# A change to a kernel

A Trainium2 kernel in Tile for eight cores. Each change is traced through the code before it is run; then its result is given, and at the end why.

## The inputs

From the reference program:

~~~python
kernel_name = 'mk_flamingo_gated_d1_seqx_r4_a90fb8'
~~~

The reference program's inputs, by name, type and shape, before any split over the cores:

~~~text
x: bfloat16 [2, 1024, 256]
ctx_1024: bfloat16 [2, 77, 256]
g_xattn: bfloat16 [1]
g_ffn: bfloat16 [1]
L0_xattn_Wq: bfloat16 [256, 256]
L0_xattn_bq: bfloat16 [256]
L0_xattn_Wk: bfloat16 [256, 256]
L0_xattn_bk: bfloat16 [256]
L0_xattn_Wv: bfloat16 [256, 256]
L0_xattn_bv: bfloat16 [256]
L0_xattn_Wo: bfloat16 [256, 256]
L0_xattn_bo: bfloat16 [256]
L0_ffn_Wg: bfloat16 [256, 8]
L0_ffn_W1: bfloat16 [8, 256, 512]
L0_ffn_W2: bfloat16 [8, 256, 512]
L0_ffn_W3: bfloat16 [8, 512, 256]
~~~

## The kernel

This version passes the check below.

~~~python
import concourse.bass as bass
from concourse import dve_ops, mybir
from concourse.libnrt import PhysicalAddress, get_dma_mask_from_physical, logical_to_physical_core_id
from concourse.kernels.custom_comms.operand import DstId, remote_transfer
F32, F16, BF, I32 = mybir.dt.float32, mybir.dt.float16, mybir.dt.bfloat16, mybir.dt.int32
ACT = mybir.ActivationFunctionType
ALU = mybir.AluOpType
AX = mybir.AxisListType
PE, AC, DV, PL = mybir.EngineType.PE, mybir.EngineType.Activation, mybir.EngineType.DVE, mybir.EngineType.Pool
def input_shard_spec():
    return {
        "x": ("core_a", ("core_b", "hbm"), None),
        "ctx_1024": ("core_a", None, None),
    }
def phys(lg, parity):
    return logical_to_physical_core_id(lg, parity, trn_type="TRN2")
def kernel(tc, ins, outs):
    nc = tc.nc
    out = outs[0]
    x, ctx = ins["x"], ins["ctx_1024"]
    S, SP = 77, 80
    I = lambda n: ins["L0_" + n]
    mm = nc.tensor.matmul
    TK = [slice(0, 128), slice(128, 256)]
    ENG = {PE, AC, DV, PL}
    with (
        tc.sbuf_pool(name="sb", bufs=1) as sb,
        tc.sbuf_pool(name="wk", bufs=2) as wk,
        tc.psum_pool(name="pa", bufs=1) as psa,
    ):
        def T(shape, dt, name):
            return sb.tile(shape, dt, name=name)
        acc = psa.tile([128, 512], F32, name="acc")
        py2 = [psa.tile([128, 2, 256], F32, name=f"py{i}") for i in range(2)]
        x_sb, ctx_sb = T([128, 2, 256], BF, "x_sb"), T([S, 256], BF, "ctx_sb")
        Wk, Wv, Wq, Wo = (T([128, 2, 256], BF, n) for n in ("Wk_", "Wv_", "Wq_", "Wo_"))
        Wg = T([128, 2, 9], BF, "Wg_")
        bqk, bvo, gts = T([4, 128], BF, "bqk"), T([128, 2, 256], BF, "bvo"), T([128, 2], BF, "gts")
        W1, W2, W3 = T([128, 8, 2, 512], BF, "W1_"), T([128, 8, 2, 512], BF, "W2_"), T([128, 8, 4, 256], BF, "W3_")
        idh, tri, ones, wz = (T([128, 128], F16, n) for n in ("idh", "tri", "ones", "wz"))
        hm8, hm = T([128, 8], F16, "hm8"), T([128, 8, SP], F16, "hm")
        ioti, iotr = T([128, 256], I32, "ioti"), T([128, 256], F16, "iotr")
        iotpi, iotp = T([128, 4], I32, "iotpi"), T([128, 4], F32, "iotp")
        epsc, zero8 = T([128, 1], F32, "epsc"), T([128, 8], F32, "zero8")
        Va = T([S, 16, 17], F16, "Va")
        st, mv, rs = T([128, 4, 6], F32, "st"), T([128, 4, 2], F32, "mv"), T([128, 4], F32, "rs")
        xn, xnT, xTr = T([128, 2, 256], F16, "xn"), T([128, 2, 2, 128], F16, "xnT"), T([128, 2, 2, 128], BF, "xTr")
        qT, cT = T([128, 2, 2, 128], F16, "qT"), T([128, 2, S], F16, "cT")
        bqkT, kt, Kbd = T([128, 4], F32, "bqkT"), T([128, 2, SP], F16, "kt"), T([128, 2, 8, SP], F16, "Kbd")
        nm_, PT = T([128, 2, 16], BF, "nm_"), T([S, 2, 16, 128], F16, "PT")
        x1, yn, tg = T([128, 2, 256], F16, "x1"), T([128, 2, 256], F16, "yn"), T([128, 2], F32, "tg")
        WoT, boT = T([128, 2, 256], BF, "WoT"), T([128, 2, 128], BF, "boT")
        Phi, Plo, ncs, lgX = T([128, 2, 9], F16, "Phi"), T([128, 2, 9], F16, "Plo"), T([128, 8], F32, "ncs"), T([128, 2, 9], F32, "lgX")
        l9, lgt, top = T([128, 2, 9], F32, "l9"), T([128, 2, 8], F32, "lgt"), T([128, 2, 8], F32, "top")
        M, R1 = T([128, 2, 8], F16, "M"), T([128, 2, 8], F32, "R1")
        cnti, basei, cum = T([1, 8], I32, "cnti"), T([1, 8], I32, "basei"), T([128, 8], F32, "cum")
        G, gm, GA = T([128, 2, 8], F32, "G"), T([128, 2, 2], F32, "gm"), T([128, 2, 2], F16, "GA")
        m1, th, hit = T([128, 2, 8], F32, "m1"), T([128, 2], F32, "th"), T([128, 2], F32, "hit")
        wA, wAh = T([128, 2, 2], F32, "wA"), T([128, 2, 2], F16, "wAh")
        gsb, wsb = T([128, 2, 256], F16, "gsb"), T([128, 2, 256], F16, "wsb")
        ypk, ysb = T([128, 2, 768], BF, "ypk"), T([128, 4, 256], BF, "ysb")
        mine = T([128, 2, 256], BF, "mine")
        every = [T([128, 8, 256], BF, f"every{t}") for t in range(2)]
        kc = lambda w: w.rearrange("(c p) n -> p c n", p=128)
        def evac(eng, dst, src):
            if eng == "a":
                nc.scalar.activation(dst, src, ACT.Identity)
            else:
                nc.vector.tensor_copy(dst, src)
        with (
            tc.psum_pool(name="ps", bufs=5) as psp,
            tc.manual_schedule(engines=ENG),
        ):
            def bank():
                return psp.tile([128, 512], F32, tag="b", name="b")
            def dummies(n):
                for _ in range(n):
                    mm(acc[:, 0:128], lhsT=wz[:], rhs=wz[:], start=True, stop=True)
            nc.sync.dma_start(out=x_sb[:], in_=x[0].rearrange("(t p) d -> p t d", t=2))
            nc.scalar.dma_start(out=ctx_sb[:], in_=ctx[0])
            nc.scalar.preload_act_table_set("natural_log_exp_and_others")
            nc.sync.dma_start(out=Wk[:], in_=kc(I("xattn_Wk")[:, :]))
            nc.sync.dma_start(out=Wq[:], in_=kc(I("xattn_Wq")[:, :]))
            nc.gpsimd.dma_start(out=bqk[2:4, :], in_=I("xattn_bk")[:].rearrange("(c p) -> c p", p=128))
            nc.gpsimd.dma_start(out=bqk[0:2, :], in_=I("xattn_bq")[:].rearrange("(c p) -> c p", p=128))
            nc.sync.dma_start(out=Wo[:], in_=kc(I("xattn_Wo")[:, :]))
            nc.sync.dma_start(out=Wv[:], in_=kc(I("xattn_Wv")[:, :]))
            nc.sync.dma_start(out=Wg[:, :, 0:8], in_=kc(I("ffn_Wg")[:, :]))
            for e in range(8):
                nc.sync.dma_start(out=W1[:, e], in_=kc(I("ffn_W1")[e]))
                nc.sync.dma_start(out=W2[:, e], in_=kc(I("ffn_W2")[e]))
                nc.sync.dma_start(out=W3[:, e], in_=kc(I("ffn_W3")[e]))
            nc.vector.memset(wz[:], 0.0)
            nc.vector.memset(ones[:], 1.0)
            nc.vector.memset(hm8[:], 0.25)
            nc.vector.memset(epsc[:], 1e-5)
            nc.vector.memset(zero8[:], 0.0)
            nc.vector.memset(Wg[:, :, 8:9], 1.0 / 256)
            nc.vector.memset(Va[:], 1.0)
            for i in range(2):
                nc.vector.memset(py2[i][:], 0.0)
            nc.gpsimd.affine_select(out=idh[:], in_=ones[:], compare_op=ALU.is_equal, fill=0.0, base=0,
                                    pattern=[[-1, 128]], channel_multiplier=1)
            nc.gpsimd.affine_select(out=hm8[:], in_=hm8[:], compare_op=ALU.is_ge, fill=0.0, base=0,
                                    pattern=[[-16, 8]], channel_multiplier=1)
            nc.gpsimd.affine_select(out=hm8[:], in_=hm8[:], compare_op=ALU.is_ge, fill=0.0, base=15,
                                    pattern=[[16, 8]], channel_multiplier=-1)
            nc.gpsimd.dma_start(out=bvo[:, 1, :], in_=I("xattn_bo")[:].partition_broadcast(128))
            nc.gpsimd.dma_start(out=bvo[:, 0, :], in_=I("xattn_bv")[:].partition_broadcast(128))
            nc.gpsimd.dma_start(out=gts[:, 0:1], in_=ins["g_xattn"][:].partition_broadcast(128))
            nc.gpsimd.dma_start(out=gts[:, 1:2], in_=ins["g_ffn"][:].partition_broadcast(128))
            nc.gpsimd.affine_select(out=tri[:], in_=ones[:], compare_op=ALU.is_ge, fill=0.0, base=0,
                                    pattern=[[1, 128]], channel_multiplier=-1)
            nc.gpsimd.iota(ioti[:], pattern=[[1, 256]], base=1, channel_multiplier=0)
            nc.gpsimd.iota(iotpi[:], pattern=[[128, 4]], base=1, channel_multiplier=1)
            nc.gpsimd.tensor_copy(iotr[:], ioti[:])
            nc.gpsimd.tensor_copy(iotp[:], iotpi[:])
            nc.scalar.activation(hm[:], hm8[:].unsqueeze(2).to_broadcast([128, 8, SP]), ACT.Identity)
            dummies(18)
            def stats(i, src):
                nc.vector.bn_stats(st[:, i, :], src)
                nc.vector.bn_aggr(mv[:, i, :], st[:, i, :])
            def rstd(i):
                nc.scalar.activation(rs[:, i:i + 1], mv[:, i, 1:2], ACT.Ln, bias=epsc[:])
                nc.scalar.activation(rs[:, i:i + 1], rs[:, i:i + 1], ACT.Exp, scale=-0.5)
            def norm(i, src, dst):
                nc.vector.tensor_scalar(dst, src, mv[:, i, 0:1], rs[:, i:i + 1], ALU.subtract, ALU.mult)
            def transp(src):
                p = bank()
                for c in range(2):
                    mm(p[:, c * 128:(c + 1) * 128], lhsT=src[:, c * 128:(c + 1) * 128], rhs=idh[:], start=True, stop=True)
                return p
            def Q_mm(t):
                p = bank()
                for m in range(2):
                    for c in range(2):
                        mm(p[:, m * 128:(m + 1) * 128], lhsT=Wq[:, c, m * 128:(m + 1) * 128], rhs=xnT[:, t, c, :], start=c == 0, stop=c == 1)
                nc.scalar.activation(qT[:, t, 0, :], p[:, 0:128], ACT.Identity, bias=bqkT[:, 0:1])
                nc.vector.tensor_scalar(qT[:, t, 1, :], p[:, 128:256], bqkT[:, 1:2], None, ALU.add)
            def smax(t, g):
                p = bank()
                m, h0 = g // 2, (g % 2) * 4
                mm(p[:, 0:4 * S].rearrange("p (h k) -> p h k", k=S), lhsT=qT[:, t, m, :], rhs=Kbd[:, m, h0:h0 + 4, 0:S], start=True, stop=True)
                nc.vector.tensor_reduce(
                    nm_[:, t, 4 * g:4 * g + 4], p[:, 0:4 * S].rearrange("p (h k) -> p h k", k=S), AX.X, ALU.max, negate=True)
            def probs(t, g):
                p = bank()
                m, h0 = g // 2, (g % 2) * 4
                for j in range(4):
                    h = 4 * g + j
                    sl = slice(j * 128, (j + 1) * 128)
                    mm(p[:S, sl], lhsT=Kbd[:, m, h0 + j, 0:S], rhs=qT[:, t, m, :], start=True, stop=False)
                    mm(p[:S, sl], lhsT=nm_[:, t, h:h + 1].to_broadcast([128, S]), rhs=idh[:], start=False, stop=True)
                nc.scalar.activation(PT[:, t, 4 * g:4 * g + 4, :].rearrange("p h k -> p (h k)"), p[:S, :], ACT.Exp)
            def av_mm(t, g, av):
                for j in range(4):
                    h = 4 * g + j
                    mm(av[:, h * 17:(h + 1) * 17], lhsT=PT[:, t, h, :], rhs=Va[:, h, :], start=True, stop=True)
            def o_part(av):
                av3 = av[:, 0:272].rearrange("p (h d) -> p h d", d=17)
                rc = wk.tile([128, 16], F32, name="rc")
                nc.vector.reciprocal(rc[:], av3[:, :, 16])
                o = wk.tile([128, 256], F16, name="o")
                nc.vector.tensor_tensor(out=o[:].rearrange("p (h d) -> p h d", d=16), in0=av3[:, :, 0:16],
                                        in1=rc[:].unsqueeze(2).to_broadcast([128, 16, 16]), op=ALU.mult)
                return o
            def oT_part(o, eng):
                p = transp(o)
                oT = wk.tile([128, 256], F16, name="oT")
                evac(eng, oT[:], p[:, 0:256])
                return oT
            def logits_mm(oT):
                p = bank()
                for c in range(2):
                    mm(p[:, 0:9], lhsT=boT[:, c, :], rhs=Wg[:, c, :], start=c == 0, stop=False)
                for c in range(2):
                    for i, P in enumerate((Phi, Plo)):
                        mm(p[:, 0:9], lhsT=oT[:, c * 128:(c + 1) * 128], rhs=P[:, c, :], start=False, stop=c == 1 and i == 1)
                return p
            def top2(t, p):
                nc.vector.scalar_tensor_tensor(out=l9[:, t, :], in0=p[:, 0:9], scalar=tg[:, 0:1], in1=lgX[:, t, :], op0=ALU.mult, op1=ALU.add)
                nc.vector.scalar_tensor_tensor(out=lgt[:, t, :], in0=ncs[:], scalar=l9[:, t, 8:9], in1=l9[:, t, 0:8], op0=ALU.mult, op1=ALU.add)
                nc.vector.max(top[:, t, :], lgt[:, t, :])
                nc.vector.tensor_scalar(M[:, t, :], lgt[:, t, :], top[:, t, 1:2], None, ALU.is_ge)
            def x1_mm(oT):
                p = bank()
                mm(p[:, 0:256], lhsT=idh[:], rhs=bvo[:, 1, :], start=True, stop=False)
                for c in range(2):
                    mm(p[:, 0:256], lhsT=oT[:, c * 128:(c + 1) * 128], rhs=Wo[:, c, :], start=False, stop=c == 1)
                return p
            def x1_ev(t, p):
                nc.vector.scalar_tensor_tensor(out=x1[:, t, :], in0=p[:, 0:256], scalar=tg[:, 0:1], in1=x_sb[:, t, :],
                                               op0=ALU.mult, op1=ALU.add)
            stats(0, x_sb[:, 0, :])
            p = bank()
            for c in range(2):
                mm(p[:, c * S:(c + 1) * S], lhsT=ctx_sb[:, c * 128:(c + 1) * 128], rhs=idh[:S, :S], start=True, stop=True)
            nc.vector.tensor_copy(cT[:].rearrange("p c n -> p (c n)"), p[:, 0:2 * S])
            rstd(0)
            stats(1, x_sb[:, 1, :])
            rstd(1)
            norm(0, x_sb[:, 0, :], xn[:, 0, :])
            pxr = [transp(x_sb[:, t, :]) for t in range(2)]
            evac("a", xTr[:, 0].rearrange("p c n -> p (c n)"), pxr[0][:, 0:256])
            pk = bank()
            for m in range(2):
                for c in range(2):
                    mm(pk[:, m * S:(m + 1) * S], lhsT=Wk[:, c, m * 128:(m + 1) * 128], rhs=cT[:, c, :], start=c == 0, stop=c == 1)
            pb = bank()
            mm(pb[:, 0:4], lhsT=bqk[:], rhs=idh[:4, :4], start=True, stop=True)
            nc.vector.tensor_copy(bqkT[:], pb[:, 0:4])
            for m in range(2):
                nc.vector.tensor_scalar(kt[:, m, 0:S], pk[:, m * S:(m + 1) * S], bqkT[:, 2 + m:3 + m], None, ALU.add)
                nc.vector.tensor_tensor(
                    out=Kbd[:, m, :, 0:S],
                    in0=kt[:, m, 0:S].unsqueeze(1).to_broadcast([128, 8, S]),
                    in1=hm[:, :, 0:S], op=ALU.mult)
                if m == 0:
                    norm(1, x_sb[:, 1, :], xn[:, 1, :])
            p = transp(xn[:, 0, :])
            evac("a", xnT[:, 0].rearrange("p c n -> p (c n)"), p[:, 0:256])
            dummies(4)
            Q_mm(0)
            p = transp(xn[:, 1, :])
            evac("a", xnT[:, 1].rearrange("p c n -> p (c n)"), p[:, 0:256])
            evac("a", xTr[:, 1].rearrange("p c n -> p (c n)"), pxr[1][:, 0:256])
            pw = bank()
            for c in range(2):
                for a in range(2):
                    mm(pw[:, c * 256 + a * 128:c * 256 + (a + 1) * 128], lhsT=Wo[:, a, c * 128:(c + 1) * 128], rhs=idh[:], start=True, stop=True)
            smax(0, 0)
            smax(0, 1)
            Q_mm(1)
            evac("a", WoT[:].rearrange("p c n -> p (c n)"), pw[:])
            smax(0, 2)
            probs(0, 0)
            smax(0, 3)
            pv_ = bank()
            for c in range(2):
                mm(pv_[:S, 0:256], lhsT=cT[:, c, :], rhs=Wv[:, c, :], start=c == 0, stop=False)
            mm(pv_[:S, 0:256], lhsT=idh[:S, :S], rhs=bvo[:S, 0, :], start=False, stop=True)
            probs(0, 1)
            nc.scalar.activation(Va[:, :, 0:16], pv_[:S, 0:256].rearrange("p (h d) -> p h d", d=16), ACT.Identity)
            smax(1, 0)
            pr = bank()
            for a in range(2):
                for c in range(2):
                    mm(pr[:, a * 9:(a + 1) * 9], lhsT=WoT[:, c, a * 128:(a + 1) * 128], rhs=Wg[:, c, :], start=c == 0, stop=c == 1)
            for t in range(2):
                for c in range(2):
                    mm(pr[:, 18 + t * 9:27 + t * 9], lhsT=xTr[:, t, c, :], rhs=Wg[:, c, :], start=c == 0, stop=c == 1)
            for c in range(2):
                mm(pr[:, 36:45], lhsT=ones[:], rhs=Wg[:, c, :], start=c == 0, stop=c == 1)
            for c in range(2):
                mm(pr[:, 64 + c * 128:192 + c * 128], lhsT=bvo[:, 1, c * 128:(c + 1) * 128], rhs=idh[:], start=True, stop=True)
            probs(0, 2)
            nc.scalar.activation(Phi[:].rearrange("p a n -> p (a n)"), pr[:, 0:18], ACT.Identity)
            nc.scalar.activation(lgX[:].rearrange("p t n -> p (t n)"), pr[:, 18:36], ACT.Identity)
            nc.scalar.activation(ncs[:], pr[:, 36:44], ACT.Identity, scale=-1.0)
            smax(1, 1)
            probs(0, 3)
            smax(1, 2)
            nc.vector.tensor_scalar(tg[:], gts[:], 30.0, None, ALU.min)
            nc.scalar.activation(tg[:], tg[:], ACT.Exp, scale=2.0)
            smax(1, 3)
            nc.vector.tensor_scalar(tg[:], tg[:], 1.0, None, ALU.add)
            nc.vector.tensor_tensor(out=Plo[:].rearrange("p a n -> p (a n)"), in0=pr[:, 0:18], in1=Phi[:].rearrange("p a n -> p (a n)"), op=ALU.subtract)
            nc.vector.reciprocal(tg[:], tg[:])
            nc.vector.tensor_copy(boT[:].rearrange("p a n -> p (a n)"), pr[:, 64:320])
            nc.vector.tensor_scalar(tg[:], tg[:], -2.0, 1.0, ALU.mult, ALU.add)
            av0 = bank()
            probs(1, 0)
            av_mm(0, 0, av0)
            av_mm(0, 1, av0)
            probs(1, 1)
            av_mm(0, 2, av0)
            av_mm(0, 3, av0)
            probs(1, 2)
            o0 = o_part(av0)
            av1 = bank()
            av_mm(1, 0, av1)
            probs(1, 3)
            oT0 = oT_part(o0, "v")
            av_mm(1, 1, av1)
            lg0 = logits_mm(oT0)
            px0 = x1_mm(oT0)
            av_mm(1, 2, av1)
            top2(0, lg0)
            x1_ev(0, px0)
            av_mm(1, 3, av1)
            o1 = o_part(av1)
            oT1 = oT_part(o1, "a")
            stats(2, x1[:, 0, :])
            rstd(2)
            prk = bank()
            mm(prk[:, 0:8], lhsT=tri[:], rhs=M[:, 0, :], start=True, stop=True)
            nc.vector.tensor_tensor(out=R1[:, 0, :], in0=prk[:, 0:8], in1=M[:, 0, :], op=ALU.mult)
            lg1 = logits_mm(oT1)
            px1 = x1_mm(oT1)
            norm(2, x1[:, 0, :], yn[:, 0, :])
            top2(1, lg1)
            mm(prk[:, 8:16], lhsT=tri[:], rhs=M[:, 1, :], start=True, stop=False)
            mm(prk[:, 8:16], lhsT=ones[:], rhs=M[:, 0, :], start=False, stop=True)
            for t in range(2):
                mm(prk[:, 16:24], lhsT=ones[:], rhs=M[:, t, :], start=t == 0, stop=t == 1)
            x1_ev(1, px1)
            stats(3, x1[:, 1, :])
            rstd(3)
            nc.vector.tensor_scalar(cnti[:], prk[0:1, 16:24], 1.0, None, ALU.max)
            nc.vector.tensor_tensor(out=R1[:, 1, :], in0=prk[:, 8:16], in1=M[:, 1, :], op=ALU.mult)
            nc.vector.tensor_copy(cum[:], prk[:, 16:24])
        with (
            tc.sbuf_pool(name="mk", bufs=2) as mk,
            tc.psum_pool(name="pm", bufs=1) as pm,
            tc.manual_schedule(engines=ENG),
        ):
            kr = {}
            for eng, vals in ((nc.tensor, (1,)), (nc.scalar, (1, 2, 4, 256, 260)), (nc.vector, (1, 4, 256, 260))):
                kr[eng] = {v: eng.to_reg(v) for v in vals}
            _, n_e = nc.values_load_multi_w_load_instructions(
                cnti[0:1, 0:8], engines=[PE, AC, DV], min_val=1, max_val=256,
                skip_runtime_bounds_check_because="a sum of a 0/1 mask over 256 tokens, at least 1")
            def pat(eng, n, step, num):
                k = kr[eng]
                return [(k[1], n), (k[step] if step else 0, k[num]), (0, k[1]), (0, k[1])]
            def shapes(e):
                q = 3 * (e % 4)
                rp = nc.tensor.shape_register(q)
                nc.tensor.move_shape([rp], [pat(nc.tensor, n_e[e], 0, 1)])
                ra = [nc.scalar.shape_register(q + i) for i in range(3)]
                nc.scalar.move_shape(ra, [pat(nc.scalar, n_e[e], 256, 4), pat(nc.scalar, n_e[e], 260, 4), pat(nc.scalar, n_e[e], 256, 2)])
                rd = [nc.vector.shape_register(q + i) for i in range(2)]
                nc.vector.move_shape(rd, [pat(nc.vector, n_e[e], 256, 4), pat(nc.vector, n_e[e], 260, 4)])
                return rp, ra, rd
            def perm(e):
                t_ = mk.tile([128, 2, 256], BF, name="perm", bufs=4)
                for t in range(2):
                    nc.vector.tensor_scalar(t_[:, t, :], iotr[:], R1[:, t, e:e + 1], None, ALU.is_equal)
                return t_
            def gather(e):
                p = pm.tile([128, 2, 256], F32, tag="xg", name="pxg")
                rp, ra, _ = R[e]
                for c in range(2):
                    for t in range(2):
                        mm(p[:, c, :].shape_from_register(rp), lhsT=yn[:, t, c * 128:(c + 1) * 128],
                           rhs=perms[e][:, t, :].shape_from_register(rp), start=t == 0, stop=t == 1)
                g = mk.tile([128, 2, 256], BF, name="xg", bufs=3)
                nc.scalar.activation(g[:].shape_from_register(ra[2]), p[:].shape_from_register(ra[2]), ACT.Identity)
                return g
            def up(W, e, g, tag):
                p = pm.tile([128, 4, 256], F32, tag=tag, name="p" + tag)
                rp = R[e][0]
                for j in range(4):
                    for c in range(2):
                        mm(p[:, j, :].shape_from_register(rp), lhsT=W[:, e, c, j * 128:(j + 1) * 128],
                           rhs=g[:, c, :].shape_from_register(rp), start=c == 0, stop=c == 1)
                return p
            def bcast(src, dst):
                for k in range(2):
                    for t in range(2):
                        mm(acc[:, k * 256 + t * 128:k * 256 + (t + 1) * 128], lhsT=src[:, t, k:k + 1].to_broadcast([128, 128]),
                           rhs=idh[:], start=True, stop=True)
                nc.scalar.activation(dst[:].rearrange("p k n -> p (k n)"), acc[:], ACT.Identity)
            def slots():
                nc.vector.tensor_tensor_scan(G[:, 0, :], cum[:], zero8[:], 0.0, ALU.add, ALU.add)
                nc.vector.tensor_tensor(out=cum[:], in0=G[:, 0, :], in1=cum[:], op=ALU.subtract)
                nc.vector.tensor_scalar(basei[:], cum[0:1, :], 512.0, None, ALU.min)
                nc.vector.tensor_tensor(out=G[:], in0=M[:], in1=cum[:].unsqueeze(1).to_broadcast([128, 2, 8]), op=ALU.mult)
                nc.vector.tensor_tensor(out=G[:], in0=G[:], in1=R1[:], op=ALU.add)
                nc.vector.tensor_reduce(gm[:, :, 0], G[:], AX.X, ALU.max)
                nc.vector.tensor_reduce(gm[:, :, 1], G[:], AX.X, ALU.add)
                nc.vector.tensor_tensor(out=gm[:, :, 1], in0=gm[:, :, 1], in1=gm[:, :, 0], op=ALU.subtract)
                nc.vector.tensor_copy(GA[:], gm[:])
            def diff(t):
                nc.vector.scalar_tensor_tensor(out=th[:, t:t + 1], in0=top[:, t, 0:1], scalar=top[:, t, 1:2], in1=rs[:, 2 + t:3 + t],
                                               op0=ALU.subtract, op1=ALU.mult)
            def weights():
                for t in range(2):
                    nc.vector.tensor_scalar(m1[:, t, :], lgt[:, t, :], top[:, t, 0:1], None, ALU.is_equal)
                for t in range(2):
                    nc.vector.scalar_tensor_tensor(out=G[:, t, :], in0=G[:, t, :], scalar=gm[:, t, 0:1], in1=m1[:, t, :],
                                                   op0=ALU.is_equal, op1=ALU.mult, accum_out=hit[:, t:t + 1])
                nc.vector.tensor_scalar(hit[:], hit[:], -0.5, None, ALU.add)
                nc.vector.tensor_tensor(out=hit[:], in0=hit[:], in1=th[:], op=ALU.mult)
                nc.vector.tensor_scalar(wAh[:, :, 0], hit[:], 0.5, None, ALU.add)
                nc.vector.tensor_scalar(wAh[:, :, 1], hit[:], -1.0, 0.5, ALU.mult, ALU.add)
            ohs = {}
            def onehot(b):
                ab = []
                for k, eng in enumerate((nc.vector, nc.vector)):
                    o_ = mk.tile([128, 256], F16, name=f"oh{k}")
                    eng.scalar_tensor_tensor(out=o_[:], in0=gsb[:, k, :], scalar=iotp[:, b:b + 1], in1=wsb[:, k, :],
                                             op0=ALU.is_equal, op1=ALU.mult)
                    ab.append(o_)
                oh = ohs[b] = mk.tile([128, 256], F16, name="oh", bufs=4)
                nc.gpsimd.tensor_tensor(out=oh[:], in0=ab[0][:], in1=ab[1][:], op=ALU.add)
            R, xgs, hs, perms = {}, {}, {}, {}
            perms[0] = perm(0)
            norm(3, x1[:, 1, :], yn[:, 1, :])
            R[0] = shapes(0)
            xgs[0] = gather(0)
            perms[1] = perm(1)
            R[1] = shapes(1)
            xgs[1] = gather(1)
            slots()
            for t in range(2):
                diff(t)
            _, base = nc.values_load_multi_w_load_instructions(
                basei[0:1, 0:8], engines=[AC], min_val=0, max_val=512,
                skip_runtime_bounds_check_because="clamped to 512")
            perms[2] = perm(2)
            for e in range(9):
                if e < 8:
                    rp, ra, rd = R[e]
                    pu = up(W1, e, xgs[e], "u")
                    su = mk.tile([128, 4, 260], BF, name="su")
                    nc.scalar.activation(su[:, :, 0:256].shape_from_register(ra[1]), pu[:].shape_from_register(ra[0]), ACT.Silu)
                    pv = up(W2, e, xgs[e], "v")
                    if e + 2 < 8:
                        R[e + 2] = shapes(e + 2)
                        xgs[e + 2] = gather(e + 2)
                    h = hs[e] = mk.tile([128, 4, 256], BF, name="hT")
                    nc.vector.custom_op(dve_ops.TENSOR_TENSOR_REDUCE, out=h[:].shape_from_register(rd[0]),
                                        in0=pv[:].shape_from_register(rd[0]), in1=su[:, :, 0:256].shape_from_register(rd[1]), s1=1.0)
                    if e + 3 < 8:
                        perms[e + 3] = perm(e + 3)
                if e == 0:
                    nc.scalar.activation(th[:], th[:], ACT.Tanh, scale=0.5)
                    weights()
                if e >= 1:
                    f = e - 1
                    py = py2[f % 2]
                    rf = R[f][0]
                    for c in range(2):
                        for j in range(4):
                            mm(py[:, c, :].shape_from_register(rf), lhsT=W3[:, f, j, c * 128:(c + 1) * 128],
                               rhs=hs[f][:, j, :].shape_from_register(rf), start=j == 0, stop=j == 3)
                    nc.scalar.activation(ypk[:, :, bass.ds(base[f], 256)], py[:], ACT.Identity)
                if e == 1:
                    bcast(GA, gsb)
                if e == 2:
                    bcast(wAh, wsb)
                if 3 <= e < 7:
                    onehot(e - 3)
            pt = [pm.tile([128, 4, 256], F32, tag="u", name="pt0")[:, 0, :], pm.tile([128, 4, 256], F32, tag="v", name="pt1")[:, 0, :],
                  pm.tile([128, 2, 256], F32, tag="xg", name="pt2")[:, 0, :], py2[0][:, 0, :]]
            for b in range(4):
                for c in range(2):
                    mm(pt[b][:, c * 128:(c + 1) * 128], lhsT=ypk[:, c, b * 128:(b + 1) * 128], rhs=idh[:], start=True, stop=True)
                evac("av"[b % 2], ysb[:, b, :], pt[b])
            for t in range(2):
                for b in range(4):
                    mm(acc[:, t * 256:(t + 1) * 256], lhsT=ohs[b][:, TK[t]], rhs=ysb[:, b, :],
                       start=b == 0 and t == 0, stop=b == 3, skip_group_check=True)
            flat = out.rearrange("b s d -> (b s) d").rearrange("(r t p) d -> t p r d", r=8, t=2)
            with tc.collective(replica_groups=[list(range(8))], shared_outs=[e[:] for e in every], sems=2) as cc:
                for t in range(2):
                    nc.vector.scalar_tensor_tensor(out=mine[:, t, :], in0=acc[:, t * 256:(t + 1) * 256], scalar=tg[:, 1:2],
                                                   in1=x1[:, t, :], op0=ALU.mult, op1=ALU.add)
                for arm in tc.SwitchCoreId([PL, mybir.EngineType.SP, AC], n=512):
                    rank = arm.logical % 8
                    lead = arm.logical - rank
                    me, dst = arm.pa.phys, phys(lead, arm.node_id_4)
                    if rank != 0:
                        pa = PhysicalAddress.from_phys(dst)
                        for t in range(2):
                            cc.remote_dma_fused([remote_transfer(
                                dst_ids=[DstId(rid=pa.rid, pnc=pa.pnc)],
                                dma_engine_mask=get_dma_mask_from_physical(me, dst),
                                remote_sem=cc.sems[t].sem,
                                src=mine[:, t, :],
                                dst=every[t][:, rank, :])])
                    else:
                        cc.wait_entry_barrier(synchronizes=[])
                        for t in range(2):
                            tot = sum(bin(get_dma_mask_from_physical(phys(lead + r, arm.node_id_4), me)).count("1")
                                      for r in range(1, 8))
                            cc.wait_inc(cc.sems[t], tot, acquire=[every[t][:]])
                        for t in range(2):
                            nc.scalar.dma_start(out=flat[t, :, 0, :], in_=mine[:, t, :])
                        for t in range(2):
                            nc.sync.dma_start(out=flat[t, :, 1:8, :], in_=every[t][:, 1:8, :])
~~~

## The check

Each version is built for the chip and then run in the instruction-level simulator with its race detector on. The run must end, and the outputs must be finite and agree with the reference within bounds. A version can fail by a data race, a semaphore race, a deadlock, NaN or inf, wrong values, a read of memory that it has not written, or a refusal by the build. The simulator fills memory that was never written with NaN and refuses most reads of bytes that still belong to an earlier tile. Tile gives a tile its slot at its first write; tiles of one tag take their slots in the order in which the code first writes them, while other ready work may be reordered; a deadlock over slots is found when the kernel is built.

## Change 1, to the kernel above

~~~diff
--- before.py
+++ after.py
@@ -76,6 +76,7 @@
             def dummies(n):
                 for _ in range(n):
                     mm(acc[:, 0:128], lhsT=wz[:], rhs=wz[:], start=True, stop=True)
+            nc.vector.memset(Wg[:, :, 8:9], 1.0 / 256)
             nc.sync.dma_start(out=x_sb[:], in_=x[0].rearrange("(t p) d -> p t d", t=2))
             nc.scalar.dma_start(out=ctx_sb[:], in_=ctx[0])
             nc.scalar.preload_act_table_set("natural_log_exp_and_others")
@@ -95,7 +96,6 @@
             nc.vector.memset(hm8[:], 0.25)
             nc.vector.memset(epsc[:], 1e-5)
             nc.vector.memset(zero8[:], 0.0)
-            nc.vector.memset(Wg[:, :, 8:9], 1.0 / 256)
             nc.vector.memset(Va[:], 1.0)
             for i in range(2):
                 nc.vector.memset(py2[i][:], 0.0)
@@ -177,10 +177,11 @@
                     for i, P in enumerate((Phi, Plo)):
                         mm(p[:, 0:9], lhsT=oT[:, c * 128:(c + 1) * 128], rhs=P[:, c, :], start=False, stop=c == 1 and i == 1)
                 return p
-            def top2(t, p):
+            def top2(t, p, between):
                 nc.vector.scalar_tensor_tensor(out=l9[:, t, :], in0=p[:, 0:9], scalar=tg[:, 0:1], in1=lgX[:, t, :], op0=ALU.mult, op1=ALU.add)
                 nc.vector.scalar_tensor_tensor(out=lgt[:, t, :], in0=ncs[:], scalar=l9[:, t, 8:9], in1=l9[:, t, 0:8], op0=ALU.mult, op1=ALU.add)
                 nc.vector.max(top[:, t, :], lgt[:, t, :])
+                between()
                 nc.vector.tensor_scalar(M[:, t, :], lgt[:, t, :], top[:, t, 1:2], None, ALU.is_ge)
             def x1_mm(oT):
                 p = bank()
@@ -285,28 +286,29 @@
             lg0 = logits_mm(oT0)
             px0 = x1_mm(oT0)
             av_mm(1, 2, av1)
-            top2(0, lg0)
-            x1_ev(0, px0)
+            top2(0, lg0, lambda: None)
             av_mm(1, 3, av1)
             o1 = o_part(av1)
             oT1 = oT_part(o1, "a")
+            x1_ev(0, px0)
             stats(2, x1[:, 0, :])
             rstd(2)
             prk = bank()
             mm(prk[:, 0:8], lhsT=tri[:], rhs=M[:, 0, :], start=True, stop=True)
-            nc.vector.tensor_tensor(out=R1[:, 0, :], in0=prk[:, 0:8], in1=M[:, 0, :], op=ALU.mult)
             lg1 = logits_mm(oT1)
             px1 = x1_mm(oT1)
             norm(2, x1[:, 0, :], yn[:, 0, :])
-            top2(1, lg1)
+            nc.vector.tensor_tensor(out=R1[:, 0, :], in0=prk[:, 0:8], in1=M[:, 0, :], op=ALU.mult)
+            top2(1, lg1, lambda: x1_ev(1, px1))
             mm(prk[:, 8:16], lhsT=tri[:], rhs=M[:, 1, :], start=True, stop=False)
             mm(prk[:, 8:16], lhsT=ones[:], rhs=M[:, 0, :], start=False, stop=True)
             for t in range(2):
                 mm(prk[:, 16:24], lhsT=ones[:], rhs=M[:, t, :], start=t == 0, stop=t == 1)
-            x1_ev(1, px1)
-            stats(3, x1[:, 1, :])
+            nc.vector.bn_stats(st[:, 3, :], x1[:, 1, :])
+            nc.vector.tensor_scalar(cnti[:], prk[0:1, 16:24], 1.0, None, ALU.max)
+            nc.vector.bn_aggr(mv[:, 3, :], st[:, 3, :])
             rstd(3)
-            nc.vector.tensor_scalar(cnti[:], prk[0:1, 16:24], 1.0, None, ALU.max)
+            nc.scalar.preload_act_table_set("silu_and_others")
             nc.vector.tensor_tensor(out=R1[:, 1, :], in0=prk[:, 8:16], in1=M[:, 1, :], op=ALU.mult)
             nc.vector.tensor_copy(cum[:], prk[:, 16:24])
         with (
@@ -317,9 +319,6 @@
             kr = {}
             for eng, vals in ((nc.tensor, (1,)), (nc.scalar, (1, 2, 4, 256, 260)), (nc.vector, (1, 4, 256, 260))):
                 kr[eng] = {v: eng.to_reg(v) for v in vals}
-            _, n_e = nc.values_load_multi_w_load_instructions(
-                cnti[0:1, 0:8], engines=[PE, AC, DV], min_val=1, max_val=256,
-                skip_runtime_bounds_check_because="a sum of a 0/1 mask over 256 tokens, at least 1")
             def pat(eng, n, step, num):
                 k = kr[eng]
                 return [(k[1], n), (k[step] if step else 0, k[num]), (0, k[1]), (0, k[1])]
@@ -386,17 +385,19 @@
                 nc.vector.tensor_scalar(wAh[:, :, 1], hit[:], -1.0, 0.5, ALU.mult, ALU.add)
             ohs = {}
             def onehot(b):
-                ab = []
-                for k, eng in enumerate((nc.vector, nc.vector)):
-                    o_ = mk.tile([128, 256], F16, name=f"oh{k}")
-                    eng.scalar_tensor_tensor(out=o_[:], in0=gsb[:, k, :], scalar=iotp[:, b:b + 1], in1=wsb[:, k, :],
-                                             op0=ALU.is_equal, op1=ALU.mult)
-                    ab.append(o_)
+                ab = [mk.tile([128, 256], F16, name=f"oh{k}") for k in range(2)]
+                nc.vector.scalar_tensor_tensor(out=ab[0][:], in0=gsb[:, 0, :], scalar=iotp[:, b:b + 1], in1=wsb[:, 0, :],
+                                               op0=ALU.is_equal, op1=ALU.mult)
+                nc.vector.tensor_scalar(ab[1][:], gsb[:, 1, :], iotp[:, b:b + 1], None, ALU.is_equal)
                 oh = ohs[b] = mk.tile([128, 256], F16, name="oh", bufs=4)
+                nc.gpsimd.tensor_tensor(out=ab[1][:], in0=ab[1][:], in1=wsb[:, 1, :], op=ALU.mult)
                 nc.gpsimd.tensor_tensor(out=oh[:], in0=ab[0][:], in1=ab[1][:], op=ALU.add)
             R, xgs, hs, perms = {}, {}, {}, {}
             perms[0] = perm(0)
             norm(3, x1[:, 1, :], yn[:, 1, :])
+            _, n_e = nc.values_load_multi_w_load_instructions(
+                cnti[0:1, 0:8], engines=[PE, AC, DV], min_val=1, max_val=256,
+                skip_runtime_bounds_check_because="a sum of a 0/1 mask over 256 tokens, at least 1")
             R[0] = shapes(0)
             xgs[0] = gather(0)
             perms[1] = perm(1)
@@ -406,7 +407,7 @@
             for t in range(2):
                 diff(t)
             _, base = nc.values_load_multi_w_load_instructions(
-                basei[0:1, 0:8], engines=[AC], min_val=0, max_val=512,
+                basei[0:1, 0:8], engines=[AC, DV], min_val=0, max_val=512,
                 skip_runtime_bounds_check_because="clamped to 512")
             perms[2] = perm(2)
             for e in range(9):
@@ -435,7 +436,11 @@
                         for j in range(4):
                             mm(py[:, c, :].shape_from_register(rf), lhsT=W3[:, f, j, c * 128:(c + 1) * 128],
                                rhs=hs[f][:, j, :].shape_from_register(rf), start=j == 0, stop=j == 3)
-                    nc.scalar.activation(ypk[:, :, bass.ds(base[f], 256)], py[:], ACT.Identity)
+                    if f < 7:
+                        nc.scalar.activation(ypk[:, :, bass.ds(base[f], 256)], py[:], ACT.Identity)
+                    else:
+                        nc.scalar.activation(ypk[:, 0, bass.ds(base[f], 256)], py[:, 0, :], ACT.Identity)
+                        nc.vector.tensor_copy(ypk[:, 1, bass.ds(base[f], 256)], py[:, 1, :])
                 if e == 1:
                     bcast(GA, gsb)
                 if e == 2:
~~~

### Trace

1. The diff, hunk by hunk.
   - (a) The memset of `Wg[:, :, 8:9]` moves ahead of the DMAs.
   - (b) `top2` gains a `between()` callback ahead of `M`.
   - (c) `x1_ev(0, px0)` moves after `oT1`, the `R1[:, 0, :]` product moves after `norm(2, ...)`, and `x1_ev(1, px1)` moves into `top2(1, ...)`. `stats(3)` is split around `cnti`, and a preload of `"silu_and_others"` is added. Touched: psum tag `b` (5 slots), `x1`, `R1`, `cnti`, `st`, `mv`.
   - (d) The load of `n_e` moves after `perms[0]` and `norm(3)`.
   - (e) In `onehot`, the second product is split over Vector and GpSimd (`oh0`, `oh1`, `oh`).
   - (f) `basei` is also loaded on DV.
   - (g) The last expert's evacuation (f = 7) is split: ACT takes `ypk[:, 0]`, Vector takes `ypk[:, 1]`.

2. Hunk (a). Who writes Wg before its readers? The memset writes column 8 of each 9-column row, and `nc.sync.dma_start(out=Wg[:, :, 0:8], ...)` writes columns 0 to 7. The bytes are disjoint, so either order gives the same contents. All nine columns still come before `pr` and `logits_mm`. If the tracker orders the DMA behind the memset, that memset is the first Vector instruction and waits on nothing.

3. Hunks (b) and (c), PSUM slots. `acc` is one bank, `py2` two, and tag `b` five, which makes eight. First writes near the end run: probs(1,0), av0, probs(1,1), probs(1,2), av1, probs(1,3), transpose of o0, lg0, px0, transpose of o1, prk, lg1, px1. Does holding `px0` longer starve a later tile?
   - The transpose of o1 needs at worst the slot of av1, whose reader `o_part(av1)` produces o1 anyway.
   - prk can take the slot of probs(1,3), freed by an ACT Exp issued earlier, or another slot already free.
   - The slot of the transpose of o0 is freed by `oT_part(o0, "v")`, before lg1 needs one.
   - The slot of lg0 is freed by the first instruction of `top2(0, ...)`, ahead of the moved work.
   - No later tile of tag `b` needs the slot of px0.

4. Hunks (b) and (c), cross-engine order under `manual_schedule`.
   - Vector runs: top2(0), o1, x1_ev(0), stats 2, norm 2, R1[0], l9, lgt and max of tile 1, x1_ev(1), M1, bn_stats, cnti, bn_aggr, R1[1], cum.
   - PE runs: lg0, px0, av_mm(1,2), av_mm(1,3), transpose of o1, prk[0:8], lg1, px1, then the matmuls that need M1.
   - ACT runs: evacuation of oT1, rstd(2), rstd(3), preload.

   Could `x1_ev(1, px1)` ahead of M1 close a cycle? It waits for px1, which needs oT1 and `Wo`, and px1 stands on PE before any matmul that reads M1. `norm(2)` waits for rstd(2), which needs stats 2, earlier on Vector. prk[0:8] needs M0, written before o1. Every edge points back, so no cycle forms.

5. prk accumulation bits. `R1[:, 0, :]` now reads `prk[:, 0:8]` later. The next PE write to that bank is `prk[:, 8:16]` with `start=True`, which reads M1, and M1 follows the R1 product on Vector. The Trainium skill's PSUM page says such a start clears bits, not data, so columns 0:8 would survive in any case. The 8:16 group finishes before 16:24 opens. No value changes.

6. `stats(3)` split. `bn_stats` reads x1[1], written by x1_ev(1) earlier on Vector. `cnti` reads `prk[0:1, 16:24]` after its group. `bn_aggr` still precedes `rstd(3)`. Same values as before.

7. The preload. Are Ln or Exp needed after it? The later ACT functions are Identity, Silu and Tanh; the last Ln/Exp pair is rstd(3), just before. The ScalarE page says loads are placed before activations that need them, so Tanh is covered even if the set lacks it. The printed lines do not show whether the library knows the set's name; other names of that form exist.

8. Hunk (d). `n_e` is read only inside `shapes`, first called at `R[0] = shapes(0)`, below the new load. `perm(0)` uses `iotr` and `R1`, and `norm(3)` uses rs; neither uses n_e. `cnti` was written in the previous block. PE, AC and DV each load as before, and the load waits on no later work.

9. Hunk (e). The Vector `tensor_scalar` writes 0 or 1 in F16 from `gsb[:, 1, :]` and an F32 scalar column. GpSimd multiplies by `wsb[:, 1, :]`, with all operands in SBUF, so its lack of PSUM access does not matter. One times an F16 weight is exact, which matches the fused form. Is the GpSimd pair safe? The second add reads what the in-place multiply wrote on the same partitions, and Tile tracks that dependency. Slots: oh0 and oh1 have two each; for b = 2 the Vector write to the slot of b = 0 waits for GpSimd's add of b = 0, which waits only on Vector work of b = 0. `oh` has four slots for four tiles.

10. Hunk (f). Registers on Vector: 4 constants, 8 of `n_e`, 8 of `base`, 20 in all. ACT holds 5 + 8 + 8 = 21 in the version that passes. `basei` is written by `slots()` above the load, and min 0, max 512 hold through the clamp.

11. Hunk (g), bounds and bank. `ypk` has 768 columns, and 512 + 256 = 768, so the dynamic slice stays inside. `py2[1]` is 2 × 256 × 4 = 2048 bytes, one bank, and ACT and Vector both read it. Is that a bank conflict? Tile's bank tracker serializes two engines within one PSUM tensor, so the reads do not overlap; `Q_mm` splits a bank the same way between these engines.

12. Hunk (g), order of writes. Expert f writes 256 columns from base[f], with garbage past its count that the next expert overwrites. With counts of 64 each, f = 6 writes 384..639 and f = 7 writes 448..703. So Vector's half must land after ACT's f = 6 write. The two writes go to the same tile with register offsets spanning 0..767, and Tile records the write-after-write, adding the wait. The PE reads of `ypk[:, 1, ...]` at `pt` then depend on Vector's write the same way. Counts sum to 512, so columns 0..511 are all written.

13. Operand legality of the copy: F32 PSUM in, BF SBUF out, one tensor input, start aligned to 2 bytes. Columns of py beyond n hold the zero memset or older finite sums.

14. Weighing. No step leaves a fault open. The riskiest access is `nc.vector.tensor_copy(ypk[:, 1, bass.ds(base[f], 256)], py[:, 1, :])`, which overlaps ACT's f = 6 write; it is closed by the tracked dependency on `ypk` over the bounds `min_val=0, max_val=512`. Remaining doubt lies in that dynamic tracking and in the preload's set name. The forecast is a pass.

Verdict before the run: it passes the check (chance of passing: 86 in 100).

### Result

The version passed the check.

## Why change 1 passed

A near version read memory that it had not written, or went out of bounds:

~~~text
concourse.bass_interp.WorkerFailure: Worker process crashed during simulation: 1 (exit code 1), 2 (exit code 1), 3 (exit code 1), 4 (exit code 1), 5 (exit code 1), 6 (exit code 1), 7 (exit code 1), 8 (exit code 1)
Worker 1 raised RuntimeError: Attempt to read data for sbuf tensor yn_146 (id: 46) accessed memory that's uninitialized
(The other workers' errors are in this exception's `raised`, and on stderr.)
~~~

From that version to this one:

~~~diff
--- before.py
+++ after.py
@@ -298,4 +298,5 @@
             lg1 = logits_mm(oT1)
             px1 = x1_mm(oT1)
+            norm(2, x1[:, 0, :], yn[:, 0, :])
             nc.vector.tensor_tensor(out=R1[:, 0, :], in0=prk[:, 0:8], in1=M[:, 0, :], op=ALU.mult)
             top2(1, lg1, lambda: x1_ev(1, px1))
~~~

The easiest place to break was the reshuffled Vector sequence between `px1 = x1_mm(oT1)` and `top2(1, lg1, ...)`, where lines were moved past each other. The line that keeps it right is `norm(2, x1[:, 0, :], yn[:, 0, :])`, the only writer of `yn[:, 0, :]`; `norm(3, x1[:, 1, :], yn[:, 1, :])` writes only the other half.

`gather` reads both halves: `lhsT=yn[:, t, c * 128:(c + 1) * 128]` for t = 0 and 1. The near version differs by that one line. Its message, an uninitialized read of `yn_146`, fits the t = 0 matmul of `gather(0)`; the message names the tensor but not the instruction, so that pairing is likely, not stated.

The rule is the checker's: an ordinary matmul's read of bytes never written is refused. Ordering cannot supply a missing writer.

In the passing version the inputs of `norm(2, ...)` are also ready: `x1_ev(0, px0)` writes `x1[:, 0, :]`, `stats(2, ...)` fills `mv`, and `rstd(2)` fills `rs`, all written earlier in the code. The split last evacuation also holds: `ypk` has 768 columns and 512 + 256 = 768. The pass says nothing more about the chip.

The trace in hindsight. The forecast was right. Step 4 decided it for the moved lines: it lists "norm 2" after stats 2 and checks that rstd(2) feeds it, though it never names `gather` as the reader of `yn[:, 0, :]`. Step 3's statement "No later tile of tag `b` needs the slot of px0" stands after a recount: with five slots, px0, the transpose of o1, prk, lg1 and px1 are five tiles, and no tile of tag `b` follows px1. The build settles the doubt in step 7 over the name `"silu_and_others"`, and the run settles the overlapping `ypk` writes of step 12 for the simulator. Step 12's dependency over register offsets rested on unseen builder behaviour.

To carry over. When a change reorders lines within a long engine sequence, list for each tile half, such as `yn[:, 0, :]`, its sole writer and first reader, and check that the writer still stands in the code.
